# A change to a kernel

A Trainium2 kernel in raw Bass. Each change is traced through the code before it is run; then its result is given, and at the end why.

## The inputs

From the reference program:

~~~python
kernel_name = 'mk_gnn_preln_d4_gnn_r32_db1a64'
~~~

The reference program's inputs, by name, type and shape:

~~~text
x: float32 [3125, 256]
src: int32 [53125]
dst: int32 [53125]
edge_attr_3: float32 [53125, 3]
edge_type_3: int32 [53125]
edge_weight: float32 [53125]
node_type_4: int32 [3125]
L0_gnn_W: float32 [256, 256]
L0_gnn_b: float32 [256]
L0_gnn_W1: float32 [256, 256]
L0_gnn_b1: float32 [256]
L0_gnn_W2: float32 [256, 256]
L0_gnn_b2: float32 [256]
L1_gnn_W: float32 [256, 256]
L1_gnn_b: float32 [256]
L2_gnn_W_Q: float32 [3, 4, 8, 32, 32]
L2_gnn_W_K: float32 [3, 4, 8, 32, 32]
L2_gnn_W_V: float32 [3, 4, 8, 32, 32]
L2_gnn_W_E: float32 [3, 3, 8, 32, 32]
L2_gnn_mu: float32 [3, 8, 3]
L2_gnn_Wo: float32 [3, 256, 256]
L2_gnn_bo: float32 [3, 256]
L2_gnn_ln1_g: float32 [3, 256]
L2_gnn_ln1_b: float32 [3, 256]
L2_gnn_ln2_g: float32 [3, 256]
L2_gnn_ln2_b: float32 [3, 256]
L2_gnn_w1: float32 [3, 256, 1024]
L2_gnn_b1: float32 [3, 1024]
L2_gnn_w2: float32 [3, 1024, 256]
L2_gnn_b2: float32 [3, 256]
L2_gnn_out_g: float32 [256]
L2_gnn_out_b: float32 [256]
L3_gnn_W: float32 [256, 256]
L3_gnn_a_src: float32 [8, 32]
L3_gnn_a_dst: float32 [8, 32]
L3_gnn_edge_W: float32 [256, 3]
L3_gnn_edge_b: float32 [256]
L3_gnn_bias: float32 [256]
~~~

## The kernel

This version passes the check below. Parts that the changes do not touch are left out, as marked.

~~~python
import concourse.bass as bass
from concourse import mybir
from contextlib import ExitStack
F32 = mybir.dt.float32
I32 = mybir.dt.int32
U8 = mybir.dt.uint8
ALU = mybir.AluOpType
ACT = mybir.ActivationFunctionType
AX = mybir.AxisListType
P = 128
N = 3125
NB = 25
NP = NB * P
D = 256
H = 8
HD = D // H
HC = HD + 1
VC = H * HC
# ... lines 19 to 25 left out
KT = 4
# ... lines 27 to 30 left out
WT = 16
WP, WQ, WG = WT // 2, WT // 4, NT // WT
# ... lines 33 to 36 left out
FAR = 1.0e30
SRC, DST = 0, 1
assert NPR % (2 * GP) == 0 and NB % U == 0 and T % 22 == 0 and NT % WT == 0 and NT % 4 == 0 and CH <= P
def wait(eng, sem, value):
    if isinstance(value, int) and value <= 0:
        return
    eng.wait_ge(sem, value)
    if not isinstance(value, int):
        eng.nop(nofuse=True)
# ... lines 46 to 49 left out
def spread(ap, axis, count):
    shape = list(ap.shape)
    shape.insert(axis, count)
    return ap.unsqueeze(axis).broadcast_to(shape)
# ... lines 54 to 58 left out
class Stage:
# ... lines 60 to 71 left out
    def sb(self, name, shape, dt=F32):
        return self.stack.enter_context(self.nc.sbuf_tensor(f"{self.name}_{name}", shape, dt))
    def ps(self, name, shape, dt=F32):
        return self.stack.enter_context(self.nc.psum_tensor(f"{self.name}_{name}", shape, dt))
# ... lines 76 to 114 left out
def load_edges(nc, c, a):
    with Stage(nc, "edges") as st:
# ... lines 117 to 124 left out
        total = st.ps("total", [P, NB + 1])
        flips = [st.ps(f"flips{s}", [P, 512]) for s in range(2)]
        product = [st.ps(f"product{s}", [P, 512]) for s in range(2)]
# ... lines 128 to 255 left out
def source_degrees(nc, c):
# ... lines 257 to 260 left out
    with Stage(nc, "degrees") as st:
        size, size_i, nothing = st.sb("size", [P, NB]), st.sb("size_i", [P, NB], I32), st.sb("nil", [P, NB])
# ... lines 263 to 272 left out
        sums, degree = st.ps("sums", [HI, 512]), st.ps("degree", [P, 512])
        rows = st.ps("rows", [P, 512])
# ... lines 275 to 391 left out
def load_pairs(nc, c, copies):
    with Stage(nc, "meta") as st:
# ... lines 394 to 402 left out
        meta_ps = [st.ps(f"meta_ps{f}", [P, 4, P]) for f in range(4)]
        key_ps, some_ps = st.ps("key_ps", [CH, 4, P]), st.ps("some_ps", [P, 512])
        origin_ps, heads_ps = some_ps[0:CH, 0:4], some_ps[0:H, P:2 * P]
        first_ps, last_ps = st.ps("first_ps", [H, NT]), st.ps("last_ps", [H, NT])
# ... lines 407 to 425 left out
        def _(dve):
# ... lines 427 to 431 left out
            dve.tensor_copy(ends[:, 0, :], c.ident[:, 0:1].broadcast_to([P, H]))
            dve.tensor_copy(ends[:, 1, :], c.ident[:, P - 1:P].broadcast_to([P, H]))
            dve.tensor_scalar(clipped[:, :, :], c.raw[:, :, :, 0], float(NP - 1), None, ALU.min).then_inc(clipped_ready, 1)
            dve.memset(masks[:, :, :, :], -FAR)
# ... lines 436 to 462 left out
            dve.tensor_scalar(masks[:, :, 0, 1:], differ[:, :, 1:], -FAR, None, ALU.mult)
            then(dve.tensor_scalar(masks[:, :, 1, 0:P - 1], differ[:, :, 1:], -FAR, None, ALU.mult))
            then(dve.tensor_tensor(differ[:, :, :], key_t[:, :, :], spread(key_t[:, :, 0], 2, P), ALU.not_equal))
            then(dve.tensor_scalar(masks[:, :, 2, :], differ[:, :, :], -FAR, None, ALU.mult))
            then(dve.tensor_tensor(differ[:, :, :], key_t[:, :, :], spread(key_t[:, :, P - 1], 2, P), ALU.not_equal))
            then(dve.tensor_scalar(masks[:, :, 3, :], differ[:, :, :], -FAR, None, ALU.mult))
# ... lines 469 to 472 left out
            dve.tensor_scalar(c.links[:, 0:2 * NT], apart[:, :, :].rearrange("p t s -> p (t s)"), -FAR, None, ALU.mult)
# ... lines 474 to 574 left out
def linear(nc, c, name, source, weights, columns, finish, after=None):
    with Stage(nc, name) as st:
        here, here_ready = [st.sb(f"here{s}", [P, D]) for s in range(2)], st.sem("here_ready")
        turned = [st.sb(f"turned{s}", [P, 2, P]) for s in range(2)]
        flips = [st.ps(f"flips{s}", [P, 2, P]) for s in range(2)]
        product = [st.ps(f"product{s}", [P, columns]) for s in range(2)]
# ... lines 581 to 631 left out
def two_layers(nc, c, name, source, w1, b1, chunks, func, w2, finish):
    with Stage(nc, name) as st:
# ... lines 634 to 636 left out
        flips = st.ps("flips", [P, 2, P])
        before = [st.ps(f"before{s}", [P, chunks, P]) for s in range(2)]
        product = [st.ps(f"product{s}", [P, D]) for s in range(2)]
# ... lines 640 to 701 left out
def spread_sum(nc, c, name):
    ring, hots, wides = 4, 3, 8
    with Stage(nc, name) as st:
# ... lines 705 to 714 left out
        mixed = [st.ps(f"mixed{s}", [P, 4, 2, P]) for s in range(2)]
        message = [st.ps(f"message{s}", [P, 4, D]) for s in range(2)]
# ... lines 717 to 721 left out
        added = [st.sem(f"added{k}") for k in range(KT)]
# ... lines 723 to 727 left out
        def _(pool):
# ... lines 729 to 732 left out
            for n in range(quads):
                pool.wait_ge(row_ready, n + 1)
                for u in range(4):
                    if u % 2 == 0:
                        pool.wait_ge(delivered, 2 * n + u // 2 + 1)
                    wait(pool, added[u], 16 * n)
                    pool.indirect_dma_start(c.sum_rows[u],
                                            bass.IndirectOffsetOnAxis(ap=row_of[:, 4 * n + u:4 * n + u + 1], axis=0),
                                            rows[n % ring][:, u, :], None, compute_op=ALU.add).then_inc(added[u], 16)
            for k in range(KT):
                pool.wait_ge(added[k], 16 * quads)
        @block.sync
        def _(sp):
            def load_wide(n):
                if n < quads:
# ... lines 748 to 750 left out
                    sp.dma_start(wide[n % wides][:, :, :].rearrange("p t e -> p (t e)"),
                                 own.broadcast_to([P, 4 * P])).then_inc(wide_landed[n % wides], 16)
# ... lines 753 to 817 left out
        def _(act):
            def deliver(n):
                for i in range(2):
                    act.wait_ge(message_ready, 2 * n + i + 1)
                    for k in range(2):
                        wait(act, added[2 * i + k], 16 * (n - ring + 1))
# ... lines 824 to 872 left out
def between_sums(nc, c, name, bias, w1, b1, w2, b2, w):
    CN, held = NB // U, 4
# ... lines 875 to 887 left out
    with Stage(nc, name) as st:
        others = [st.sb(f"other{k}", [P, NB, D])[:, :, :] for k in range(2)]
# ... lines 890 to 897 left out
        flips = [st.ps(f"flips{s}", [P, 512]) for s in range(2)]
        before = [st.ps(f"before{s}", [P, 512]) for s in range(2)]
        product = [st.ps(f"product{s}", [P, 512]) for s in range(held)]
# ... lines 901 to 922 left out
        def _(dve):
# ... lines 924 to 944 left out
            def add_up(t):
                i = drawn[(UP, t)]
                dve.wait_ge(product_ready, i + 1)
                dve.tensor_tensor(part[:, t % 2, :], product[i % held][:, 0:D], b2, ALU.add).then_inc(mid, 1)
# ... lines 949 to 968 left out
            def scale_next(t):
                i = drawn[(NEXT, t)]
                dve.wait_ge(product_ready, i + 1)
                dve.tensor_scalar(c.q[:, t, 0:D], product[i % held][:, 0:D], c.dinv[:, DST, t:t + 1], None, ALU.mult
# ... lines 973 to 1047 left out
        def _(pe):
# ... lines 1049 to 1055 left out
            def work(i):
# ... lines 1057 to 1065 left out
                if kind == NEXT:
                    p = drawn[(NEXT, t)]
                    wait(pe, product_free, p - held + 1)
                    for k in range(2):
                        last = pe.matmul(product[p % held][:, 0:D], turned[i % 3][:, k, :], w[:, k, :], start=k == 0,
                                         stop=k == 1)
                    last.then_inc(product_ready, 1)
            def down(t):
                p = drawn[(UP, t)]
                pe.wait_ge(hidden_ready, t + 1)
                wait(pe, product_free, p - held + 1)
                for j in range(2):
                    last = pe.matmul(product[p % held][:, 0:D], hidden[t % 2][:, j, :], w2[:, j, :], start=j == 0, stop=j == 1)
# ... lines 1079 to 1086 left out
def gather_sum(nc, c, name, table, target, encode, offset):
    ring, hots_held, held, dblock, codes = 8, 3, 4, 4, 6
    with Stage(nc, name) as st:
        rows = [st.sb(f"rows{s}", [P, 4, D]) for s in range(ring)]
        hot = [st.sb(f"hot{s}", [P, 4, P]) for s in range(hots_held)]
        sums = [st.ps(f"sums{s}", [P, 512]) for s in range(held)]
# ... lines 1093 to 1095 left out
        code = [st.sb(f"code{s}", [P, 2, D]) for s in range(codes)]
        code_ps = [st.ps(f"code_ps{s}", [P, 2, D]) for s in range(dblock)]
        landed = [st.sem(f"landed{s}") for s in range(ring)]
        hot_ready, sums_ready, added, cleared, coded, code_ready = (
            st.sem(x) for x in ("hot_ready", "sums_ready", "added", "cleared", "coded", "code_ready"))
        code_stored = [st.sem(f"code_stored{s}") for s in range(codes)]
# ... lines 1102 to 1104 left out
        def _(pool):
            for n in range(NT // 4):
                wait(pool, sums_ready, 2 * (n - ring + 1))
# ... lines 1108 to 1115 left out
        def _(dve):
            def mark(n):
                wait(dve, sums_ready, 2 * (n - hots_held + 1))
                dve.tensor_tensor(hot[n % hots_held][:, :, :], spread(c.count[:, :], 1, 4),
                                  spread(c.local[:, 4 * n:4 * n + 4], 2, P), ALU.is_equal).then_inc(hot_ready, 1)
            def add(j, b):
                wait(dve, sums_ready, j + 1)
                if j:
                    wait(dve, added, j)
# ... lines 1125 to 1127 left out
                dve.tensor_tensor(to, to, sums[j % held][:, 0:D], ALU.add).then_inc(added, 1)
            def shift(j):
                if j < NT // 2:
                    wait(dve, coded, j + 1)
                    wait(dve, code_stored[j % codes], 16 * (j // codes))
                    dve.scalar_tensor_tensor(code[j % codes][:, :, :], code_ps[j % dblock][:, :, :], 0.0,
                                             spread(offset, 1, 2), ALU.max, ALU.add).then_inc(code_ready, 1)
            for n in range(hots_held):
                mark(n)
            dve.tensor_tensor(place[:, :], c.ident[:, 0:FT], c.ident[:, FT:2 * FT], ALU.add).then_inc(spread_out, 1)
            dve.wait_ge(spread_out, 1)
            dve.tensor_tensor(place[:, :], place[:, :], c.ident[:, 2 * FT:3 * FT], ALU.add).then_inc(spread_out, 1)
            dve.wait_ge(spread_out, 2)
            dve.tensor_tensor(place[:, :], place[:, :], c.ident[:, 3 * FT:4 * FT], ALU.add).then_inc(spread_out, 1)
            dve.wait_ge(spread_out, 3)
            dve.tensor_tensor(wide[:, :, :], spread(encode, 1, FT), spread(place[:, :], 2, D), ALU.mult
                              ).then_inc(spread_out, 1)
            dve.memset(target[:, :, :], 0.0).then_inc(cleared, 1)
            shift(0)
            shift(1)
            for n in range(NT // 4):
                if n % 4 == 0:
                    blocks = load_blocks(nc, mybir.EngineType.DVE, c, 2 * n, 8)
                shift(2 * n + 2)
                add(2 * n, blocks[2 * n % 8])
                shift(2 * n + 3)
                add(2 * n + 1, blocks[2 * n % 8 + 1])
                if n + hots_held < NT // 4:
                    mark(n + hots_held)
        @block.tensor
        def _(pe):
            def encoded(j):
                if j < NT // 2:
                    g = 2 * j // FT
                    wait(pe, fields_landed[g % 2], 64 * (g // 2 + 1))
                    wait(pe, code_ready, j - dblock + 1)
                    pe.matmul(code_ps[j % dblock][:, :, :].rearrange("p k d -> p (k d)"), fields[g % 2][:, :],
                              wide[:, 2 * j % FT:2 * j % FT + 2, :].rearrange("p t d -> p (t d)"), start=True, stop=True
                              ).then_inc(coded, 1)
            def total(j):
                n = j // 2
                wait(pe, hot_ready, n + 1)
                wait(pe, landed[n % ring], 64 * (n // ring + 1))
                wait(pe, added, j - held + 1)
                for k in range(2):
                    u = j % 2 * 2 + k
                    last = pe.matmul(sums[j % held][:, 0:D], hot[n % hots_held][:, u, :], rows[n % ring][:, u, :],
                                     start=k == 0, stop=k == 1)
                last.then_inc(sums_ready, 1)
            pe.wait_ge(spread_out, 4)
            for j in range(dblock - 1):
                encoded(j)
            for j in range(NT // 2):
                encoded(j + dblock - 1)
                total(j)
        @block.sync
        def _(sp):
            def load_fields(g):
                own = slice(g * FT, min((g + 1) * FT, NT))
                if g * FT < NT:
                    wait(sp, coded, (g - 1) * FT // 2)
                    for f in range(4):
                        sp.dma_start(fields[g % 2][f * FT:f * FT + own.stop - own.start, :], c.field_rows[f, own, :]
                                     ).then_inc(fields_landed[g % 2], 16)
            load_fields(0)
            load_fields(1)
            for j in range(NT // 2):
                sp.wait_ge(code_ready, j + 1)
                sp.dma_start(c.code_rows[:, 2 * j:2 * j + 2, :], code[j % codes][:, :, :]).then_inc(code_stored[j % codes], 16)
                if j % (FT // 2) == FT // 2 - 1:
                    load_fields(j // (FT // 2) + 2)
            for s in range(codes):
                sp.wait_ge(code_stored[s], 16 * len(range(s, NT // 2, codes)))
def fetch(nc, name, copies):
    with Stage(nc, name) as st:
        landed = st.sem("landed")
        block = st.block()
        @block.sync
        def _(sp):
            for to, source in copies:
                sp.dma_start(to, source).then_inc(landed, 16)
# ... lines 1209 to 1215 stand in the diff
        turn8 = [st.sb(f"turn8_{k}", [P, WT * P], U8) for k in range(2)]
        hot8 = [st.sb(f"hot8_{k}", [P, WT * P], U8) for k in range(2)]
        pens = [st.sb(f"pens{k}", [P, 4, P]) for k in range(2)]
        first_hot = [st.sb(f"first_hot{k}", [H, P]) for k in range(2)]
        turned = [st.sb(f"turned{k}", [P, 4, P]) for k in range(2)]
        hot = [st.sb(f"hot{k}", [P, 4, P]) for k in range(2)]
# ... lines 1222 to 1228 stand in the diff
        gap, fall, diag = st.sb("gap", [H, 1]), st.sb("fall", [H, 1]), st.sb("diag", [H, H])
        pick, other = st.sb("pick", [P, 2, WT]), st.sb("other", [P, 2])
        query = [st.ps(f"query{k}", [P, 4, D]) for k in range(2)]
        sums = [st.ps(f"sums{k}", [P, VC]) for k in range(held)]
        small = st.ps("small", [P, 512])
        flat_ps, below_ps = small[:, 0:P], small[:, P:2 * P]
# ... lines 1235 to 1240 stand in the diff
            summed, joined = st.sem("summed"), st.sem("joined")
        landed = [st.sem(f"landed{s}") for s in range(ring)]
        turn_landed, hot_landed, pens_landed = (
# ... lines 1244 to 1254 stand in the diff
            return ap.rearrange("p (h d) -> p h d", h=H)
        @block.gpsimd
        def _(pool):
            for n in range(WG * WQ):
                wait(pool, weighted_ready, n - ring + 1)
                for u in range(4):
                    t = n * 4 + u
                    pool.indirect_dma_start(rows[n % ring][:, u, :], None, table,
                                            bass.IndirectOffsetOnAxis(ap=index_of[:, t:t + 1], axis=0)
                                            ).then_inc(landed[n % ring], 16)
            for s in range(ring):
                pool.wait_ge(landed[s], 64 * len(range(s, WG * WQ, ring)))
        @block.sync
        def _(sp):
            def load_turn(n):
                wait(sp, turned_ready, (n - 1) * WQ)
                sp.dma_start(turn8[n % 2][:, :], c.turned_rows[:, n * WT * P:(n + 1) * WT * P]
                             ).then_inc(turn_landed[n % 2], 16)
            def load_hot(n):
                wait(sp, hot_ready, (n - 1) * WQ)
                sp.dma_start(hot8[n % 2][:, :], c.hot_rows[:, n * WT * P:(n + 1) * WT * P]
                             ).then_inc(hot_landed[n % 2], 16)
            def load_pens(n):
                wait(sp, zz_ready, n - 1)
                wait(sp, shrink_ready, n - 2)
                own = c.mask_rows[n * WT:(n + 1) * WT, 0:4 * P]
                sp.dma_start(pens[n % 2][:, :, :].rearrange("p k e -> p (k e)"), spread(own, 1, H)
                             ).then_inc(pens_landed[n % 2], 16)
                sp.dma_start(first_hot[n % 2][:, :], c.mask_rows[n * WT:n * WT + 1, 4 * P:5 * P].broadcast_to([H, P])
                             ).then_inc(pens_landed[n % 2], 16)
            def load_codes(n):
                if not typed:
                    for q in range(n * WQ, (n + 1) * WQ):
                        wait(sp, multiplied, q - codes + 1)
                        sp.dma_start(code[q % codes][:, :, :], c.code_rows[:, 4 * q:4 * q + 4, :]
                                     ).then_inc(code_landed[q % codes], 16)
            load_turn(0)
            for n in range(WG):
                load_codes(n)
                if n + 1 < WG:
                    load_turn(n + 1)
                load_pens(n)
                load_hot(n)
        @block.vector
        def _(dve):
            def product(n, q):
                quad = n * WQ + q
                wait(dve, query_ready, quad + 1)
                if typed:
                    wait(dve, landed[quad % ring], 64 * (quad // ring + 1))
                    other = rows[quad % ring][:, :, 0:D]
                else:
                    wait(dve, code_landed[quad % codes], 16 * (quad // codes + 1))
                    other = code[quad % codes][:, :, :]
                dve.tensor_tensor(prods[q % 2][:, :, :], query[q % 2][:, :, :], other, ALU.mult).then_inc(multiplied, 1)
            def reduce(n, q):
                quad = n * WQ + q
                wait(dve, multiplied, quad + 1)
                own = score[:, 4 * q:4 * q + 4, :]
                last = dve.tensor_reduce(own.rearrange("p k h -> p (k h)"),
                                         prods[q % 2][:, :, :].rearrange("p k (h d) -> p (k h) d", h=H), AX.X, ALU.add)
                if typed:
                    if q == WQ - 1:
                        last.then_inc(score_ready, 1)
                else:
                    last.then_inc(summed, 1)
            def join(n, q):
                if not typed:
                    quad = n * WQ + q
                    own = score[:, 4 * q:4 * q + 4, :]
                    wait(dve, landed[quad % ring], 64 * (quad // ring + 1))
                    wait(dve, summed, quad + 1)
                    dve.tensor_tensor(own, own, rows[quad % ring][:, :, D:D + H], ALU.add).then_inc(joined, 1)
                    if q == WQ - 1:
                        wait(dve, joined, quad + 1)
                        flat = score[:, :, :].rearrange("p u h -> p (u h)")
                        dve.scalar_tensor_tensor(flat, flat, 0.2, flat, ALU.mult, ALU.max).then_inc(score_ready, 1)
            def add(m, j, b):
                wait(dve, sums_ready, m * WP + j + 1)
                wait(dve, added, m * WP + j)
                if j == 0:
                    wait(dve, rescaled, m)
                dve.tensor_tensor(at(c.acc, b), at(c.acc, b), sums[(m * WP + j) % held][:, :], ALU.add
                                  ).then_inc(added, 1)
# ... lines 1339 to 1345 stand in the diff
                dve.tensor_tensor_scan(most[:, ::-1], pens[m % 2][:, 1, ::-1], climb[:, ::-1], -FAR, ALU.add, ALU.max
                                       ).then_inc(scanned, 1)
            def spread_ends(m):
                wait(dve, scanned, 2 * m + 2)
                dve.tensor_tensor(ends[:, :, :], spread(c.each[:, :], 2, 2), spread(most[:, 0::P - 1], 1, WT), ALU.mult
                                  ).then_inc(ends_ready, 1)
            def chain_up(m):
                wait(dve, seq_ready, m + 1)
                start = up[(m - 1) % 2][:, 2 * WT - 1:2 * WT] if m else -FAR
                dve.tensor_tensor_scan(up[m % 2][:, :], c.links[:, m * 2 * WT:(m + 1) * 2 * WT], seq_ps, start,
                                       ALU.add, ALU.max).then_inc(chained, 1)
            def chain_down(m):
                wait(dve, chained, 2 * m + 1)
                links = c.links[:, m * 2 * WT + 1:(m + 1) * 2 * WT + 1]
                dve.tensor_tensor_scan(tops[:, ::-1], links[:, ::-1], up[m % 2][:, ::-1], -FAR, ALU.add, ALU.max
                                       ).then_inc(chained, 1)
            def grow(m):
                if m:
                    start = up[(m - 1) % 2][:, 2 * WT - 1:2 * WT]
                    wait(dve, chained, 2 * m + 2)
                    dve.scalar_tensor_tensor(gap[:, :], tops[:, 0:1], start, start, ALU.max, ALU.subtract
                                             ).then_inc(gap_ready, 1)
            def pick_own(m):
                wait(dve, tops_ready, m + 1)
                dve.tensor_tensor(pick[:, :, :], tops_ps.rearrange("p (u s) -> p s u", s=2), spread(c.each[:, :], 1, 2),
                                  ALU.mult).then_inc(picked, 1)
            def join_own(m):
                wait(dve, picked, 2 * m + 1)
# ... lines 1374 to 1384 stand in the diff
                wait(dve, below_ready, m)
                dve.tensor_tensor(zz[:, :], flat_ps, raised[:, :], ALU.subtract).then_inc(zz_ready, 1)
            def spread_fall(m):
                if m:
                    wait(dve, fall_ready, m)
                    dve.scalar_tensor_tensor(diag[:, :], c.ident[0:H, 0:H], fall[:, :], c.ident[0:H, 0:H], ALU.mult,
                                             ALU.subtract).then_inc(diag_ready, 1)
            def weigh(m, q):
                quad = m * WQ + q
                wait(dve, prob_ready, m + 1)
# ... lines 1395 to 1401 stand in the diff
                    wait(dve, shrink_ready, m)
                    wait(dve, added, m * WP)
                    dve.scalar_tensor_tensor(heads(at(c.acc, b)), spread(shrink_ps, 2, HC), 1.0, heads(at(c.acc, b)),
                                             ALU.add, ALU.mult).then_inc(rescaled, 1)
            dve.memset(c.acc[:, :, :], 0.0)
            for n in range(WG + 1):
                m = n - 1
                more, chain, tail = n < WG, m >= 0, m >= 1
                if chain:
                    blocks = load_blocks(nc, mybir.EngineType.DVE, c, max(m - 1, 0) * WP, 2 * WP if tail else WP)
                    before, now = blocks[0:WP], blocks[-WP:]
                if more:
                    product(n, 0)
                if chain:
                    scan_up(m)
                if tail:
                    add(m - 1, 3, before[3])
                if chain:
                    scan_down(m)
                if more:
                    reduce(n, 0)
                if chain:
                    spread_ends(m)
                if tail:
                    add(m - 1, 4, before[4])
                if more:
                    join(n, 0)
                    product(n, 1)
                if chain:
                    chain_up(m)
                if tail:
                    add(m - 1, 5, before[5])
                if chain:
                    chain_down(m)
                if more:
                    reduce(n, 1)
                if chain:
                    grow(m)
                if tail:
                    add(m - 1, 6, before[6])
                if chain:
                    pick_own(m)
                if more:
                    join(n, 1)
                if chain:
                    join_own(m)
                    reach_first(m)
                    reach_last(m)
                    spread_fall(m)
                    lower(m)
                if more:
                    product(n, 2)
                if tail:
                    add(m - 1, 7, before[7])
                if chain:
                    weigh(m, 0)
                    rescale(m, now[0])
                if more:
                    reduce(n, 2)
                if chain:
                    weigh(m, 1)
                    add(m, 0, now[0])
                if more:
                    product(n, 3)
                    join(n, 2)
                if chain:
                    weigh(m, 2)
                    add(m, 1, now[1])
                if more:
                    reduce(n, 3)
                    join(n, 3)
                if chain:
                    weigh(m, 3)
                    add(m, 2, now[2])
            for j in range(3, WP):
                add(WG - 1, j, now[j])
        @block.scalar
        def _(act):
            def turn(n, q):
                quad = n * WQ + q
                if n < WG:
                    wait(act, turn_landed[n % 2], 16 * (n // 2 + 1))
                    wait(act, query_ready, quad - 1)
                    act.activation(turned[quad % 2][:, :, :].rearrange("p u e -> p (u e)"),
                                   turn8[n % 2][:, q * 4 * P:(q + 1) * 4 * P], ACT.Copy).then_inc(turned_ready, 1)
            def widen(m, q):
                quad = m * WQ + q
                if 0 <= m < WG:
                    wait(act, hot_landed[m % 2], 16 * (m // 2 + 1))
                    wait(act, sums_ready, (quad - 1) * 2)
                    act.activation(hot[quad % 2][:, :, :].rearrange("p u e -> p (u e)"),
                                   hot8[m % 2][:, q * 4 * P:(q + 1) * 4 * P], ACT.Copy).then_inc(hot_ready, 1)
            def drop(m):
                if m >= 1:
                    wait(act, gap_ready, m)
                    act.activation(fall[:, :], gap[:, :], ACT.Exp, scale=c.linked[:, m:m + 1]).then_inc(fall_ready, 1)
            def soften(m):
# ... lines 1499 to 1506 stand in the diff
                m = n - 1
                widen(m, 1)
                turn(n + 1, 0)
                drop(m)
                turn(n + 1, 1)
                soften(m)
                widen(m, 2)
                turn(n + 1, 2)
                widen(m, 3)
                turn(n + 1, 3)
                widen(n, 0)
        @block.tensor
        def _(pe):
            def ask(n, q, b):
                quad = n * WQ + q
                wait(pe, turned_ready, quad + 1)
                wait(pe, multiplied, quad - 1)
                for u in range(4):
                    last = pe.matmul(query[q % 2][:, u, :], turned[quad % 2][:, u, :], at(c.q, b[2 * q + u // 2]),
                                     start=True, stop=True)
                last.then_inc(query_ready, 1)
            def total(m, j):
# ... lines 1529 to 1534 stand in the diff
                        last = pe.matmul(sums[(m * WP + j) % held][:, :], hot[quad % 2][:, j % 2 * 2 + k, :],
                                         weighted[:, 2 * j + k, :], start=k == 0, stop=k == 1)
                    last.then_inc(sums_ready, 1)
# ... lines 1538 to 1544 stand in the diff
            def sequence(m):
                wait(pe, ends_ready, m + 1)
                pe.matmul(seq_ps, c.head[:, :], ends[:, :, :].rearrange("p u s -> p (u s)"), start=True, stop=True
                          ).then_inc(seq_ready, 1)
            def expand(m):
                wait(pe, chained, 2 * m + 2)
                pe.matmul(tops_ps, c.heads[:, :], tops[:, :], start=True, stop=True).then_inc(tops_ready, 1)
            def unflatten(m):
                wait(pe, zz_ready, m + 1)
                if m:
                    wait(pe, diag_ready, m)
                    pe.matmul(shrink_ps, first_hot[m % 2][:, :], diag[:, :], start=True, stop=True
                              ).then_inc(shrink_ready, 1)
                pe.transpose(below_ps, zz[:, :], c.ident[:, :]).then_inc(below_ready, 1)
            near = load_blocks(nc, mybir.EngineType.PE, c, 0, WP)
            ask(0, 0, near)
            ask(0, 1, near)
            for n in range(WG + 1):
                m = n - 1
                more, ahead, chain = n < WG, n + 1 < WG, m >= 0
# ... lines 1565 to 1578 stand in the diff
                    unflatten(m)
                total(m, 0)
                total(m, 1)
                if ahead:
# ... lines 1583 to 1592 stand in the diff
                total(WG - 1, j)
class Buffers:
    pass
def matrix(w):
    return w.rearrange("(k p) n -> p k n", p=P)
def row(v, n):
    return v.rearrange("(a n) -> a n", a=1)[:, :].broadcast_to([P, n])
def layer0(nc, c, a):
    with Stage(nc, "L0") as st:
        w1, w2, next_w = (st.sb(x, [P, 2, D]) for x in ("w1", "w2", "next_w"))
        b, b2 = st.sb("b", [P, D]), st.sb("b2", [P, D])
        b1 = st.sb("b1", [P, 2])
        c.blanked = st.sem("blanked")
        with ExitStack() as prep:
            def psb(name, shape, dt=F32):
                return prep.enter_context(nc.sbuf_tensor(name, shape, dt))
            c.ones, c.blank = psb("ones", [P, P]), c.acc.rearrange("p b v -> p (b v)")[:, 0:NB * D]
            c.block, c.raw = psb("block", [P, NPR]), psb("raw", [CH, 2, PAIR, EF])
            c.pack, c.first = psb("pack", [P, T, EF]), psb("first", [P, NB + 1])
            c.start_i, c.before = psb("start_i", [P, NPR], I32), psb("before", [P, NB + 1])
            constants(nc, c)
            load_edges(nc, c, a)
            source_degrees(nc, c)
            load_pairs(nc, c, [(w1[:, :, :], matrix(a["L0_gnn_W1"])), (w2[:, :, :], matrix(a["L0_gnn_W2"])),
                               (next_w[:, :, :], matrix(a["L1_gnn_W"])),
                               (b[:, :], row(a["L0_gnn_b"], D)), (b2[:, :], row(a["L0_gnn_b2"], D)),
                               (b1[:, :], a["L0_gnn_b1"])])
        spread_sum(nc, c, "L0s")
        between_sums(nc, c, "L0m", b[:, :], w1, b1, w2, b2[:, :], next_w)
def layer1(nc, c, a):
    with Stage(nc, "L1") as st:
        b = st.sb("b", [P, D])
        encode, offset = st.sb("encode", [P, D]), st.sb("offset", [P, D])
        fetch(nc, "L1w", [(b[:, :], row(a["L1_gnn_b"], D)),
                          (encode[3 * FT:4 * FT, :], a["L3_gnn_edge_b"].rearrange("(a n) -> a n", a=1).broadcast_to([FT, D])),
                          (offset[:, :], row(a["L3_gnn_a_dst"].rearrange("h d -> (h d)"), D))] +
              [(encode[f * FT:(f + 1) * FT, :], a["L3_gnn_edge_W"][f:f + 1, :].broadcast_to([FT, D])) for f in range(3)])
        gather_sum(nc, c, "L1s", c.rows256, c.acc, encode[:, :], offset[:, :])
        opening(nc, c, a, b[:, :])
def opening(nc, c, a, bias):
    CN = NB // U
    kinds, types = a["L2_gnn_W_E"].shape[1], a["L2_gnn_W_Q"].shape[1]
    parts, lots, ring = 2 + kinds, (range(0, 3), range(3, 6), range(6, H)), 6
    with Stage(nc, "open") as st:
        kind_i, kind = st.sb("kind_i", [P, NB], I32), st.sb("kind", [P, NB])
        weights = st.sb("weights", [P, H, parts, HD])
        wk, wk_t = st.sb("wk", [P, H, HD]), st.sb("wk_t", [HD, H, P])
        we, scale = st.sb("we", [HD, H, kinds, HD]), st.sb("scale", [HD, H, kinds])
        stats = st.sb("stats", [P, U, 6])
        mean, gap, shift = (st.sb(x, [P, 2, U]) for x in ("mean", "gap", "shift"))
        var = st.sb("var", [P, U])
        here = [st.sb(f"here{s}", [P, H, types, HD]) for s in range(2)]
        turned = [st.sb(f"turned{s}", [P, 4, P]) for s in range(3)]
        key_rows = [st.sb(f"key_rows{s}", [P, kinds, D]) for s in range(2)]
        value_rows = [st.sb(f"value_rows{s}", [P, D]) for s in range(2)]
        flips = [st.ps(f"flips{s}", [P, 4, P]) for s in range(2)]
        draft = [st.ps(f"draft{s}", [P, 512]) for s in range(ring)]
        done, scaled, x_ready, safe, rooted, shifted, normed = (
            st.sem(x) for x in ("done", "scaled", "x_ready", "safe", "rooted", "shifted", "normed"))
        cleared, kind_landed, mask_ready = (st.sem(x) for x in ("cleared", "kind_landed", "mask_ready"))
        fold_landed, scaled_ready, wk_flipped, wk_turned, folded, weights_ready = (
            st.sem(x) for x in ("fold_landed", "scaled_ready", "wk_flipped", "wk_turned", "folded", "weights_ready"))
        pool_split, dve_split, act_split, flipped, turned_ready, draft_ready, values_ready, rows_ready, kept = (
            st.sem(x) for x in ("pool_split", "dve_split", "act_split", "flipped", "turned_ready", "draft_ready",
                                "values_ready", "rows_ready", "kept"))
        parked = [st.sem(f"parked{g}") for g in range(CN)]
        stored = [st.sem(f"stored{s}") for s in range(2)]
        fold_copies, puts = 3 * types + kinds + 1, 1 + kinds
        block = st.block()
        full = N // P * P
        table = c.kv_rows.rearrange("(y n) w -> n y w", y=kinds)
        kept_blocks, parked_blocks = (x.rearrange("(b p) d -> p b d", p=P) for x in (c.kept_rows, c.parked))
        def own(g):
            return slice(g * U, (g + 1) * U)
        def headed(t):
            return c.h[:, t, :].rearrange("p (h d) -> p h d", h=H)
        @block.sync
        def _(sp):
            def put(t):
                sp.wait_ge(values_ready, 3 * t + 3)
# ... lines 1673 to 1689 left out
            sp.dma_start(scale[:, :, :].rearrange("p h y -> p (h y)"),
                         a["L2_gnn_mu"][0:1, :, :].rearrange("a h y -> a (h y)").broadcast_to([HD, H * kinds])
# ... lines 1692 to 1894 left out
def dense(nc, c, a, l, mask):
# ... lines 1896 to 1915 left out
    with Stage(nc, f"L2d{l}") as st:
# ... lines 1917 to 1924 left out
        flips = [st.ps(f"flips{s}", [P, 4, P]) for s in range(2)]
        before = [st.ps(f"before{s}", [P, 4, P]) for s in range(2)]
        product = [st.ps(f"product{s}", [P, 512]) for s in range(2)]
        draft = [st.ps(f"draft{s}", [P, 512]) for s in range(2)]
# ... lines 1929 to 1958 left out
        def _(sp):
# ... lines 1960 to 1979 left out
            sp.dma_start(scale[:, :, :].rearrange("p h y -> p (h y)"),
                         a["L2_gnn_mu"][l + 1:l + 2, :, :].rearrange("a h y -> a (h y)").broadcast_to(
# ... lines 1982 to 2273 left out
def closing(nc, c, a, l):
# ... lines 2275 to 2291 left out
    with Stage(nc, f"L2d{l}") as st:
# ... lines 2293 to 2303 left out
        flips = [st.ps(f"flips{s}", [P, 512]) for s in range(2)]
        before = [st.ps(f"before{s}", [P, 4, P]) for s in range(2)]
        product = [st.ps(f"product{s}", [P, 512]) for s in range(2)]
        last_ps = [st.ps(f"last_ps{s}", [P, 512]) for s in range(2)]
# ... lines 2308 to 2661 left out
        def sb(name, shape, dt=F32):
            return ctx.enter_context(nc.sbuf_tensor(name, shape, dt))
# ... lines 2664 to 2721 left out
~~~

## The check

Each version is built for the chip and then run in the instruction-level simulator with its race detector on. The run must end, and the outputs must be finite and agree with the reference within bounds. A version can fail by a data race, a semaphore race, a deadlock, NaN or inf, wrong values, a read of memory that it has not written, or a refusal by the build. The simulator fills memory that was never written with NaN and refuses most reads of bytes that still belong to an earlier tile.

## Change 1, to the kernel above

~~~diff
--- before.py
+++ after.py
@@ -1209,7 +1209,7 @@
             sp.wait_ge(landed, 16 * len(copies))
 def attend(nc, c, name, table, width, values, typed, spare=()):
     index_of = c.typed_index if typed else c.index[:, :]
-    held, codes = 3, 4
+    held, codes = 2, 4
     with Stage(nc, name) as st:
         ring = RQ if typed else 11
         rows = list(spare) + [st.sb(f"rows{s}", [P, 4, width])[:, :, :] for s in range(ring - len(spare))]
@@ -1222,7 +1222,7 @@
         weighted = st.sb("weighted", [P, WT, VC])
         prods = [st.sb(f"prods{k}", [P, 4, D]) for k in range(2)]
         score = st.sb("score", [P, WT, H])
-        climb, most, raised, zz = (st.sb(x, [P, P]) for x in ("climb", "most", "raised", "zz"))
+        raised, zz = (st.sb(x, [P, P]) for x in ("raised", "zz"))
         ends = st.sb("ends", [P, WT, 2])
         up = [st.sb(f"up{k}", [H, 2 * WT]) for k in range(2)]
         tops = st.sb("tops", [H, 2 * WT])
@@ -1235,6 +1235,8 @@
         seq_ps = small[0:H, 2 * P:2 * P + 2 * WT]
         tops_ps = small[:, 2 * P + 32:2 * P + 32 + 2 * WT]
         shrink_ps = small[:, 2 * P + 64:2 * P + 64 + H]
+        scans = st.ps("scans", [P, 4, P])
+        prob_ps, climb, most, lifted = (scans[:, k, :] for k in range(4))
         if not typed:
             code = [st.sb(f"code{k}", [P, 4, D]) for k in range(codes)]
             code_landed = [st.sem(f"code_landed{k}") for k in range(codes)]
@@ -1244,11 +1246,12 @@
             [st.sem(f"{x}_landed{k}") for k in range(2)] for x in ("turn", "hot", "pens"))
         (turned_ready, hot_ready, query_ready, multiplied, score_ready, flat_ready, scanned, ends_ready, seq_ready,
          chained, gap_ready, fall_ready, tops_ready, picked, reached, zz_ready, diag_ready, below_ready, shrink_ready,
-         prob_ready, weighted_ready, sums_ready, added, rescaled) = (
+         prob_ready, share_ready, weighted_ready, sums_ready, added, rescaled) = (
             st.sem(x) for x in (
                 "turned_ready", "hot_ready", "query_ready", "multiplied", "score_ready", "flat_ready", "scanned",
                 "ends_ready", "seq_ready", "chained", "gap_ready", "fall_ready", "tops_ready", "picked", "reached",
-                "zz_ready", "diag_ready", "below_ready", "shrink_ready", "prob_ready", "weighted_ready", "sums_ready",
+                "zz_ready", "diag_ready", "below_ready", "shrink_ready", "prob_ready",
+                "share_ready", "weighted_ready", "sums_ready",
                 "added", "rescaled"))
         block = st.block()
         def heads(ap):
@@ -1339,7 +1342,7 @@
             def scan_up(m):
                 wait(dve, flat_ready, m + 1)
                 wait(dve, pens_landed[m % 2], 32 * (m // 2 + 1))
-                dve.tensor_tensor_scan(climb[:, :], pens[m % 2][:, 0, :], flat_ps, -FAR, ALU.add, ALU.max
+                dve.tensor_tensor_scan(climb, pens[m % 2][:, 0, :], flat_ps, -FAR, ALU.add, ALU.max
                                        ).then_inc(scanned, 1)
             def scan_down(m):
                 wait(dve, scanned, 2 * m + 1)
@@ -1374,11 +1377,11 @@
                 dve.tensor_reduce(other[:, :], pick[:, :, :], AX.X, ALU.add).then_inc(picked, 1)
             def reach_first(m):
                 wait(dve, picked, 2 * m + 2)
-                dve.scalar_tensor_tensor(raised[:, :], pens[m % 2][:, 2, :], other[:, 0:1], most[:, :], ALU.add, ALU.max
+                dve.scalar_tensor_tensor(lifted, pens[m % 2][:, 2, :], other[:, 0:1], most, ALU.add, ALU.max
                                          ).then_inc(reached, 1)
             def reach_last(m):
                 wait(dve, reached, 2 * m + 1)
-                dve.scalar_tensor_tensor(raised[:, :], pens[m % 2][:, 3, :], other[:, 1:2], raised[:, :], ALU.add,
+                dve.scalar_tensor_tensor(raised[:, :], pens[m % 2][:, 3, :], other[:, 1:2], lifted, ALU.add,
                                          ALU.max).then_inc(reached, 1)
             def lower(m):
                 wait(dve, reached, 2 * m + 2)
@@ -1395,7 +1398,8 @@
                 dve.tensor_tensor(
                     weighted[:, 4 * q:4 * q + 4, :].rearrange("p k (h d) -> p k h d", h=H)[:, :, :, 0:HD],
                     rows[quad % ring][:, :, values:values + D].rearrange("p k (h d) -> p k h d", h=H),
-                    weighted[:, 4 * q:4 * q + 4, HD::HC].unsqueeze(3).broadcast_to([P, 4, H, HD]), ALU.mult
+                    prob_ps[:, 4 * q * H:4 * (q + 1) * H].rearrange("p (k h) -> p k h", h=H).unsqueeze(3).broadcast_to(
+                        [P, 4, H, HD]), ALU.mult
                 ).then_inc(weighted_ready, 1)
             def rescale(m, b):
                 if m:
@@ -1499,8 +1503,9 @@
                 if m >= 0:
                     wait(act, below_ready, m + 1)
                     wait(act, sums_ready, m * WP)
+                    act.activation(prob_ps, below_ps, ACT.Exp).then_inc(prob_ready, 1)
                     act.activation(weighted[:, :, HD::HC], below_ps.rearrange("p (u h) -> p u h", h=H), ACT.Exp
-                                   ).then_inc(prob_ready, 1)
+                                   ).then_inc(share_ready, 1)
             for q in range(WQ):
                 turn(0, q)
             for n in range(WG + 1):
@@ -1529,6 +1534,7 @@
                 if m >= 0:
                     quad = m * WQ + j // 2
                     wait(pe, weighted_ready, quad + 1)
+                    wait(pe, share_ready, m + 1)
                     wait(pe, hot_ready, quad + 1)
                     wait(pe, added, m * WP + j - held + 1)
                     for k in range(2):
@@ -1538,7 +1544,7 @@
             def flatten(n):
                 wait(pe, score_ready, n + 1)
                 wait(pe, zz_ready, n)
-                wait(pe, prob_ready, n)
+                wait(pe, share_ready, n)
                 wait(pe, rescaled, n - 1)
                 pe.transpose(flat_ps, score[:, :, :].rearrange("p u h -> p (u h)"), c.ident[:, :]
                              ).then_inc(flat_ready, 1)
@@ -1565,14 +1571,14 @@
                 if more:
                     blocks = load_blocks(nc, mybir.EngineType.PE, c, n * WP, 2 * WP if ahead else WP)
                     now, near = blocks[0:WP], blocks[WP:]
+                if chain:
+                    sequence(m)
+                if more:
+                    ask(n, 2, now)
                 total(m - 1, 6)
                 if chain:
-                    sequence(m)
+                    expand(m)
                 total(m - 1, 7)
-                if more:
-                    ask(n, 2, now)
-                if chain:
-                    expand(m)
                 if more:
                     ask(n, 3, now)
                 if chain:
@@ -1583,10 +1589,10 @@
                     ask(n + 1, 0, near)
                 total(m, 2)
                 total(m, 3)
+                if more:
+                    flatten(n)
                 if ahead:
                     ask(n + 1, 1, near)
-                if more:
-                    flatten(n)
                 total(m, 4)
                 total(m, 5)
             for j in range(6, WP):
~~~

### Trace

1. Hunks in order.
   - `held` in `attend` goes 3 to 2, so there are two `sums` tiles.
   - `climb` and `most` leave SBUF; `raised` and `zz` stay.
   - A new PSUM tile `scans` [P,4,P] (2 KiB per partition) is cut into `prob_ps, climb, most, lifted`.
   - Semaphore `share_ready` is added.
   - `scan_up` writes the PSUM `climb`.
   - `reach_first` writes `lifted`, and `reach_last` reads it.
   - `weigh` multiplies by `prob_ps` instead of the share columns of `weighted`.
   - `soften` issues two Exp activations: `prob_ps` (prob_ready), then `weighted[:, :, HD::HC]` (share_ready).
   - `total` also waits for share_ready; `flatten` waits for share_ready in place of prob_ready.
   - PE order changes: `sequence`, `ask(n,2)`, `total(m-1,6)`, `expand`, `total(m-1,7)`; `flatten(n)` now precedes `ask(n+1,1)`.

2. PSUM space. `query` is 4*256*4 = 4096 bytes, two banks each, four in all. `sums` is 8*33*4 = 1056 bytes, one bank each, two in all. `small` and `scans` take one each: 4+2+1+1 = 8 banks. `gather_sum` also holds eight bank-sized tiles (4+4), so eight are available here. The old count was 4+3+1 = 8. SBUF shrinks.

3. Operand legality. The Trainium skill's PSUM page allows one PSUM tensor input per VectorE instruction and 4-byte writes.
   - `scan_up`: pens SBUF, flat_ps PSUM, fp32 output in PSUM.
   - `scan_down`: pens SBUF, climb PSUM.
   - `spread_ends`: `c.each`, and `most[:, 0::P-1]` (columns 0 and 127). `most` is the one operand placed in PSUM; the declaration of `c.each` is left out.
   - `reach_first`: pens, scalar `other` SBUF, most PSUM.
   - `reach_last`: pens, `other`, lifted PSUM, output `raised` SBUF.
   - `lower`: flat_ps PSUM minus `raised` SBUF. `raised` had to stay in SBUF, and it does.
   - `weigh`: rows SBUF, prob_ps PSUM.

   GpSimd and DMA touch none of `scans`.

4. Index of `prob_ps`. `below_ps` is ordered (u h), 16*8 = 128 columns. For q=0, columns 0:32 are read as k=4, h=8, broadcast over 32; for q=3, columns 96:128. These are the values that the strided share columns held. Values match.

5. First writers. `climb` is fully written by `scan_up(m)`, and `scan_down` waits for scanned 2m+1. `most` is written before spread_ends (scanned 2m+2) and reach_first. `lifted` is written before `reach_last` (reached 2m+1). `prob_ps` is written before `weigh` (prob_ready m+1). None is read unwritten.

6. Does ACT's write of `prob_ps` meet DVE in bank `scans`? `soften(m)` waits for below_ready m+1, whose transpose waits for zz_ready m+1, issued after `reach_last(m)`. All scan accesses of m are finished. Afterwards DVE reaches `scan_up(m+1)` only after `weigh(m,0)` waited for prob_ready m+1. In the other direction, `soften(m)` waits for sums_ready 8m, and `total(m-1,7)` waited for weighted_ready 4m, so `weigh(m-1,3)` has finished with `prob_ps`. Ordered both ways.

7. Does `flatten(n)` overwrite `small` under ACT? It waits for share_ready n, the later activation on ACT. The first activation is also covered: score_ready n+1 comes from DVE after `weigh(n-1,0)`, which waited for prob_ready n. Closed. `expand(m)` waits for chained 2m+2, so DVE has left seq_ps. `unflatten(m)` waits for zz_ready m+1, so tops_ps and flat_ps have been read.

8. Is `weighted` safe? `total` waits for weighted_ready quad+1 and share_ready m+1, so PE sees all 33 columns per head. ACT's share write waits for sums_ready 8m, so the old totals are done. ACT (column 32 of each 33) and DVE (columns 0:32) may now write at once, but the bytes are disjoint.

9. Does DVE meet ACT in bank `small`? `rescale(m)` for m>=1 reads `shrink_ps` after `weigh(m,0)`, which waited only for prob_ready. That now fires after the first Exp, while the second Exp still reads `below_ps` in the same bank. No wait on DVE names share_ready. The bytes are disjoint and both are reads. The Trainium skill's PSUM page counts read against read on one bank and quadrant as a collision on silicon if simultaneous. In time, `weigh(m,0)` lies between: 4*256 = 1024 elements at 1x and 0.96 GHz is over 1 µs, while the second Exp covers 128 elements, about 186+107 ns by the ScalarE page. They do not coincide in ordinary timing, yet nothing but duration separates them. Whether the check objects to two unordered reads of disjoint bytes is not shown. This remains an open risk.

10. Deadlock with held = 2. `total(m,j)` waits for added 8m+j-1, that is `add(m,j-2)`.
    - `total(m,4)` needs `add(m,2)`, the last DVE item of iteration n=m+1.
    - `total(m,5)` needs `add(m,3)`, in DVE iteration n+1 behind `product(n+1,0)` and `scan_up(n)`. Those need `ask(n+1,0)` and `flatten(n)`, both now ahead of `total(m,5)` on PE.
    - `flatten(n)` needs score_ready from `join`/`reduce` of (n,3). DVE reaches that through `add(m,1)`, `weigh(m,2)` and `product(n,3)`; PE has already issued `total(m,0..3)` and `ask(n,3)`.
    - `total(m,3)` needs `add(m,1)`, which needs only `total(m,1)`.

11. Next PE iteration. `sequence(m)` needs spread_ends, after `add(m-1,3)`. `ask(n,2)` needs multiplied 4n+1, the product (n,0). `total(m-1,6)` needs `add(m-1,4)`, issued before `chain_up`; `expand(m)` needs chain_down, which follows `add(m-1,5)`, and total 5 is done. DVE's `add(m-1,6)` needs total 6, issued before `expand`, so pick_own is then reached. `total(m-1,7)` needs `add(m-1,5)`. `ask(n,3)` needs `product(n,1)`.

12. ACT order. `widen(m,1)` waits for sums_ready 8m, `total(m-1,7)`. That does not need this iteration's `drop`, so fall_ready follows and `lower(m)` completes. `turn(n+1,1)` needs `ask(n,3)`, then `soften`. `widen(m,2)` waits for 8m+2, `widen(m,3)` for 8m+4, both before total 4. `turn(n+1,3)` needs `ask(n+1,1)`, ahead of total 4. `widen(n,0)` needs 8n-2, `total(m,5)`, which step 10 frees.

13. Ends. At n=0, PE does ask(0,2), ask(0,3), ask(1,0), flatten(0), ask(1,1), with multiplied bounds 1, 2, 3, 4 met by products (0,0) to (0,3). At n=WG the asks and `flatten` vanish; totals 5, 6 and 7 wait for adds 3, 4 and 5 in DVE's closing loop, which need totals 3, 4 and 5. It terminates.

14. Weighing. Space, operands, values, bytes and waits all close. The riskiest new access is ACT's write of `prob_ps` beside DVE's scans in one bank, closed by below_ready m+1 and by prob_ready in `weigh`. The residue is step 9, two unordered reads in bank `small`; if the version fails, a bank-conflict report there is the likeliest form. A pass is forecast with that reservation.

Verdict before the run: it passes the check (chance of passing: 69 in 100).

### Result

The version failed with a data race.

~~~text
PsumBankConflict: PSUM bank conflict (core 0): DVE READ(L2a0_small) and the earlier Activation READ(L2a0_small) both use PSUM bank 6, partitions 0-31, and nothing orders them: the earlier instruction is Activation instruction #1354 and engine DVE is only synchronized with Activation instructions through #1353.
Prior Instruction I-33300 : ACT Activation out=[dt.float32@L2a0_weighted_set+32:[[4224, 128], [33, 128]]] in=[dt.float32@L2a0_small_set+128:[[512, 128], [1, 128]], 0, 1, 0] func=ActivationFunctionType.Exp  update:S[L2a0_share_ready]++1
Current Instruction I-28772 : DVE TensorScalarPtr out=[dt.float32@acc_set:R[DVE_tmp_28770][[6600, 128], [1, 264]]] in=[dt.float32@L2a0_small_set+320:[[512, 128], [1, 8], [0, 33]], 1, dt.float32@acc_set:R[DVE_tmp_28770][[6600, 128], [1, 264]]] op0=AluOpType.add reverse0=False op1=AluOpType.mult reverse1=False apply_transpose=False is_tensor_scalar_addr=False is_scalar_tensor_tensor=True is_tensor_tensor_scan=False negate_second_output=False  update:S[L2a0_rescaled]++1
~~~

## Trying a fix

Step 9 found this fault: DVE I-28772 is `rescale` reading `shrink_ps`, ACT I-33300 (#1354) is the second Exp reading `below_ps`, both in bank 6, partitions 0-31. DVE is synchronized only through #1353, the first Exp. The repair makes `rescale` wait for `share_ready`.

~~~diff
--- before.py
+++ after.py
@@ -1405,4 +1405,5 @@
                 if m:
                     wait(dve, shrink_ready, m)
+                    wait(dve, share_ready, m + 1)
                     wait(dve, added, m * WP)
                     dve.scalar_tensor_tensor(heads(at(c.acc, b)), spread(shrink_ps, 2, HC), 1.0, heads(at(c.acc, b)),
~~~

`share_ready` m+1 marks the end of the second Exp, so `rescale(m)` follows its read of `small`. At m=0 `rescale` does nothing, and `scan_up(1)` is ordered through `flatten(1)`, which waits for `share_ready`. ACT has no wait between the two Exps, so no new cycle arises, and no space is added. The remaining risk is a later fault hidden by this early stop, such as the reordered PE work with `held` at 2. Chance of passing: 89 in 100.

The patched version passed the check.

The run confirms that ordering `rescale` after `share_ready` removes the report; the patched version was not run on a chip. The wait cures the fault and keeps the change: `weigh(m, 0)` may still start while the second Exp reads `small`. It gives up the freedom of `rescale` to overlap that Exp, which was the hazard. The same wait placed in `weigh` would also order the reads, but would hold `weigh` back too.

## Why change 1 failed

The rule goes by bank and 32-partition quadrant, whatever the bytes, and reads against reads count: the Trainium skill's PSUM page states it, and the message applies it. Before the change a single Exp read `below_ps` and its completion raised `prob_ready`, so the wait in `weigh` also covered `rescale`, which comes later on DVE.

On a chip, simultaneous reads of that bank and quadrant raise `PSUM_COLLISION` and mostly return wrong data. Here `weigh(m, 0)` lies between, over 1 µs by the DVE rate against about 0.3 µs for the second Exp, so actual overlap looks unlikely, though nothing forbids it. Not run.

The trace in hindsight. Step 9 found the exact pair and noted that no DVE wait names `share_ready`. It went wrong in weighing: it set durations against a missing order. The PSUM page it cited counts such reads as a collision when they are simultaneous, and the stated check lists a race detector; the message asks for order, not timing. Step 14 then wrote that "waits all close" while keeping step 9 as a residue, and forecast a pass.

Step 10's "needs only `total(m,1)`" is too narrow: on DVE `add(m, 1)` also stands behind `product(n, 3)`, `join(n, 2)` and `weigh(m, 2)`. That does no harm, since `ask(n, 3)` precedes `total(m, 3)` on PE, and the patched version ran to the end with `held` at 2.

Step 6 holds for the end of `weigh(m-1,3)`, and step 7 for `flatten(n)`, which `share_ready` n covers as well. Step 12's 8n-2 for `widen(n, 0)` is (4n-1)*2, equal to 8m+6, which `total(m, 5)` supplies. Step 2's eight banks recount correctly.

To carry over. When one instruction that accesses a PSUM bank is split in two with separate semaphores, check that every access by another engine to that bank in the same 32-partition quadrants is ordered, before or after, against each of the two, by a direct wait or through another engine; disjoint bytes, two reads or a long instruction in between do not replace that order.
